# A change to a kernel

A Trainium2 kernel in raw Bass. Each change is traced through the code before it is run; then its result is given, and at the end why.

## The inputs

From the reference program:

~~~python
kernel_name = 'mk_macaron_d1_jaxref_r8_6e2d94'
~~~

The reference program's inputs, by name, type and shape:

~~~text
L0_attn_x: float32 [1, 2048, 128]
L0_attn_norm1_w: float32 [128]
L0_attn_norm1_b: float32 [128]
L0_attn_norm2_w: float32 [128]
L0_attn_norm2_b: float32 [128]
L0_attn_wq: float32 [128, 128]
L0_attn_wk: float32 [128, 128]
L0_attn_wv: float32 [128, 128]
L0_attn_wo: float32 [128, 128]
L0_attn_w1: float32 [512, 128]
L0_attn_b1: float32 [512]
L0_attn_w2: float32 [128, 512]
L0_attn_b2: float32 [128]
L0_attn_ls1: float32 [128]
L0_attn_ls2: float32 [128]
L0_ffn_Wr: float32 [128, 8]
L0_ffn_Wu: float32 [7, 128, 512]
L0_ffn_Wg: float32 [7, 128, 512]
L0_ffn_Wd: float32 [7, 512, 128]
L0_ffn_Wu_s: float32 [128, 512]
L0_ffn_Wg_s: float32 [128, 512]
L0_ffn_Wd_s: float32 [512, 128]
~~~

## The kernel

This version passes the check below. Parts that the changes do not touch are left out, as marked.

~~~python
import numpy as np
import concourse.bass as bass
from concourse import mybir
from contextlib import ExitStack
fp32 = mybir.dt.float32
bf16 = mybir.dt.bfloat16
u32 = mybir.dt.uint32
i32 = mybir.dt.int32
ALU = mybir.AluOpType
ACT = mybir.ActivationFunctionType
AX = mybir.AxisListType
P = 128
D = 128
SEQ = 2048
NT = SEQ // P
CH = 4
NCH = NT // CH
HID = 512
HC = HID // P
NE = 8
NX = NE - 1
NS = (SEQ + NX * (P - 1)) // P
PAST = NS * P
EPS = 1e-5
HEADS = 16
HD = D // HEADS
WINDOW = 125
NEG = -1e30
class Chain:
    def __init__(self, eng, sem):
        self.eng, self.sem, self.n = eng, sem, 0
    def mark(self, ins):
        self.n += 1
        ins.then_inc(self.sem, 1)
        return self.n
    def link(self, ins):
        self.eng.wait_ge(self.sem, self.mark(ins))
class Consts:
    IDENT = 0
    BEFORE = IDENT + P
    IOTA8 = BEFORE + P
    KTILE = IOTA8 + NE
    ITILE = KTILE + NT
    HALF = ITILE + NS * (NX - 1)
    WIDTH = HALF + NT
# ... lines 46 to 65 left out
class SharedExpert:
    def __init__(self, nc, ctx, tag, W, hT, x_sb, lo, hi, pU, pG, pY, sg):
        def sem(name):
            return ctx.enter_context(nc.semaphore(f"{tag}_shared_{name}"))
        self.W, self.hT, self.x_sb, self.pU, self.pG, self.pY, self.sg = W, hT, x_sb, pU, pG, pY, sg
        self.lo, self.n, self.steps = lo, hi - lo, (hi - lo) * HC
        self.bufs = min(2, hi - lo)
        self.aT = ctx.enter_context(nc.sbuf_tensor(f"{tag}_shared_aT", [P, self.bufs * HC, 512], fp32))
        self.up_done = sem("up_done")
        self.silu_done = sem("silu_done")
        self.a_ready = sem("a_ready")
        self.down_done = sem("down_done")
        self.added = sem("added")
    def rows(self, c):
        return slice(512 * (self.lo + c), 512 * (self.lo + c) + 512)
    def pe_up(self, pe, k):
        c, j = divmod(k, HC)
        if k >= 2:
            pe.wait_ge(self.a_ready, k - 1)
        pe.matmul(self.pG[k % 2], self.W.Wgs[:, P * j:P * j + P], self.hT[:, self.rows(c)], start=True, stop=True)
        pe.matmul(self.pU[k % 2], self.W.Wus[:, P * j:P * j + P], self.hT[:, self.rows(c)], start=True,
                  stop=True).then_inc(self.up_done, 1)
    def pe_down(self, pe, c):
        pe.wait_ge(self.a_ready, HC * c + HC)
        if c >= 1:
            pe.wait_ge(self.added, c)
        b = HC * (c % self.bufs)
        for t in range(CH):
            for j in range(HC):
                last = pe.matmul(self.pY[:, P * t:P * t + P], self.aT[:, b + j, P * t:P * t + P], self.W.Wds[:, j, :],
                                 start=j == 0, stop=j == HC - 1)
        last.then_inc(self.down_done, 1)
    def act_silu(self, act, k):
        act.wait_ge(self.up_done, k + 1)
        if k >= 2:
            act.wait_ge(self.a_ready, k - 1)
        act.activation(self.sg[:, k % 2, :], self.pG[k % 2], ACT.Silu).then_inc(self.silu_done, 1)
    def dve_mult(self, dve, k):
        c, j = divmod(k, HC)
        dve.wait_ge(self.silu_done, k + 1)
        if c >= self.bufs:
            dve.wait_ge(self.down_done, c - self.bufs + 1)
        dve.tensor_tensor(self.aT[:, HC * (c % self.bufs) + j, :], self.pU[k % 2], self.sg[:, k % 2, :], ALU.mult
                          ).then_inc(self.a_ready, 1)
    def dve_add(self, dve, c):
        dve.wait_ge(self.down_done, c + 1)
        x = self.x_sb[:, CH * (self.lo + c):CH * (self.lo + c) + CH, :]
        dve.scalar_tensor_tensor(x, self.pY.rearrange("p (t d) -> p t d", d=D), 0.5, x, ALU.mult, ALU.add
                                 ).then_inc(self.added, 1)
FRONT = 2
FRONT_STEPS = HC * FRONT + 2
BACK = NCH - 1
GATHERED_AHEAD = 1
def gather_results(pool, C, z, gathered, g):
    for t in range(CH * g, CH * g + CH):
        pool.indirect_dma_start(z[:, t, :], None, C.ys_dram,
                                bass.IndirectOffsetOnAxis(C.get_at[:, t:t + 1], 0)).then_inc(gathered[g], 16)
def moe(nc, C, W, x_sb, z, tag, x_in, x_out):
    first = x_in is not None
    NORM_FROM = 0 if first else NCH - 1
    ctx = ExitStack()
    with ctx:
        def sb(name, shape, dt=fp32):
            return ctx.enter_context(nc.sbuf_tensor(f"{tag}_{name}", shape, dt))
        def sem(name):
            return ctx.enter_context(nc.semaphore(f"{tag}_{name}"))
        bank = [ctx.enter_context(nc.psum_tensor(f"{tag}_bank{k}", [P, 512], fp32)) for k in range(8)]
# ... lines 133 to 162 left out
        ys = sb("ys", [P, 4, D])
        shared = SharedExpert(nc, ctx, tag, W, hT, x_sb, 0, BACK if first else NCH, [b[:, :] for b in pU], [b[:, :] for b in pG],
                              pY[0][:, :], sg)
        s_x = [sem(f"x_loaded{g}") for g in range(NCH)]
        s_v = sem("dve_chain")
        s_vareps = sem("var_ready")
# ... lines 169 to 199 left out
        def _(sp):
            if first:
                for g in range(NCH):
                    sp.dma_start(x_sb[:, CH * g:CH * g + CH, :],
                                 x_in.rearrange("(t p) d -> p t d", p=P)[:, CH * g:CH * g + CH, :]
# ... lines 205 to 210 left out
            for i in range(NS):
                sp.wait_ge(e_y, i + 1)
                sp.dma_start(ys_rows[:, i, :], ys[:, i % 4, :]).then_inc(s_ys[i % 4], 16)
            if not first:
                out_rows = x_out.rearrange("(t p) d -> p t d", p=P)
                for g in range(NCH):
                    sp.wait_ge(combined, CH * (g + 1))
                    sp.dma_start(out_rows[:, CH * g:CH * g + CH, :], x_sb[:, CH * g:CH * g + CH, :]
                                 ).then_inc(s_out, 16)
                sp.wait_ge(s_out, 16 * NCH)
        @block.gpsimd
        def _(pool):
            pool.wait_ge(C.s_const, 16)
            for g in range(NORM_FROM, NCH):
                pool.wait_ge(s_vareps, g - NORM_FROM + 1)
                pool.tensor_tensor(rstd[:, CH * g:CH * g + CH], mv[:, CH * g:CH * g + CH, 1],
                                   C.c[:, Consts.HALF:Consts.HALF + CH], ALU.pow).then_inc(s_rstd, 1)
            if first:
                pool.wait_ge(C.s_zeroed, 16 * 2)
            pool.wait_ge(s_put_at, 1)
            for t in range(NT):
                pool.indirect_dma_start(C.hs_dram, bass.IndirectOffsetOnAxis(put_at[:, t:t + 1], 0),
                                        h[:, t, :], None).then_inc(s_scat, 16)
            for k in range(4):
                pool.wait_ge(s_ys[k], 16 * len(range(k, NS, 4)))
            for g in range(GATHERED_AHEAD if first else NCH):
                gather_results(pool, C, z, gathered, g)
        @block.scalar
        def _(act):
            if first:
                C.load_consts(act)
            def evac_hT(n):
                g = NORM_FROM + n
                act.wait_ge(s_tr, n + 1)
                act.activation(hT[:, 512 * g:512 * g + 512], [pX, pAT][g % 2][:, :], ACT.Copy).then_inc(s_hT, 1)
            if first:
                evac_hT(0)
                evac_hT(1)
                shared.act_silu(act, 0)
                evac_hT(2)
                shared.act_silu(act, 1)
                evac_hT(3)
            else:
                shared.act_silu(act, 0)
                evac_hT(0)
                shared.act_silu(act, 1)
            act.wait_ge(s_ex_in, 1)
            act.activation(ex[:, :, :], lg[:, :, :], ACT.Exp).then_inc(s_ex, 1)
            for k in range(2, FRONT_STEPS):
                shared.act_silu(act, k)
            def evac_xsT(i):
                act.wait_ge(e_tr, i + 1)
                act.activation(xsT[:, i % 2, :], pX[:, 0:P], ACT.Copy).then_inc(e_xsT, 1)
            def store_y(i):
                act.wait_ge(e_dn, i + 1)
                if i >= 4:
                    act.wait_ge(s_ys[i % 4], 16 * (i // 4))
                act.activation(ys[:, i % 4, :], pY[i % 2][:, 0:P], ACT.Copy).then_inc(e_y, 1)
            evac_xsT(0)
            evac_xsT(1)
            for i in range(NS):
                act.wait_ge(e_up, i + 1)
                if i >= 2:
                    act.wait_ge(e_a, i - 1)
                else:
                    act.wait_ge(shared.a_ready, FRONT_STEPS)
                act.activation(sg[:, i % 2, :], pG[i % 2][:, :], ACT.Silu).then_inc(e_silu, 1)
                if i >= 2:
                    store_y(i - 2)
                if i + 2 < NS:
                    evac_xsT(i + 2)
            store_y(NS - 2)
            store_y(NS - 1)
            act.wait_ge(e_a, NS)
            for k in range(FRONT_STEPS, shared.steps):
                shared.act_silu(act, k)
        @block.vector
        def _(dve):
            ch = Chain(dve, s_v)
            if first:
                C.make_consts(nc, dve)
            dve.memset(ones8[:, :], 1.0)
            dve.memset(onehot[:, NT, :], 0.0)
            def statistics(g):
                if first:
                    dve.wait_ge(s_x[g], 16)
                for t in range(CH * g, CH * g + CH):
                    last = dve.bn_stats(stats[:, t, :], x_sb[:, t, :])
                ch.link(last)
                for t in range(CH * g, CH * g + CH):
                    last = dve.bn_aggr(mv[:, t, :], stats[:, t, :])
                ch.link(last)
                dve.tensor_scalar(mv[:, CH * g:CH * g + CH, 1], mv[:, CH * g:CH * g + CH, 1], EPS, None,
                                  ALU.add).then_inc(s_vareps, 1)
            def normalize(g):
                dve.wait_ge(s_rstd, g - NORM_FROM + 1)
                for t in range(CH * g, CH * g + CH):
                    dve.tensor_scalar(h[:, t, :], x_sb[:, t, :], mv[:, t, 0:1], rstd[:, t:t + 1],
                                      ALU.subtract, ALU.mult).then_inc(s_h, 1)
            statistics(NORM_FROM)
            for g in range(NORM_FROM, NCH):
                if g + 1 < NCH:
                    statistics(g + 1)
                normalize(g)
            plog = pR[:, 0:NT * NE].rearrange("p (t e) -> p t e", e=NE)
            dve.wait_ge(s_lg, 1)
            ch.link(dve.tensor_reduce(top[:, :], plog, AX.X, ALU.max))
            dve.tensor_tensor(lg[:, :, :], plog, top[:, :].unsqueeze(2).to_broadcast([P, NT, NE]),
                              ALU.subtract).then_inc(s_ex_in, 1)
            dve.wait_ge(s_ex_in, 1)
            ch.link(dve.tensor_scalar(cnt[:, :, :].rearrange("p e t -> p (e t)"),
                                      lg[:, :, :].rearrange("p t e -> p (t e)"), 0.0, -float(NE),
                                      ALU.is_ge, ALU.mult))
            cand = cnt[:, :, :].rearrange("p e t -> p (e t)").rearrange("p (t e) -> p t e", e=NE)
            iota = C.c[:, Consts.IOTA8:Consts.IOTA8 + NE].unsqueeze(1).to_broadcast([P, NT, NE])
            ch.link(dve.tensor_tensor(cand, cand, iota, ALU.add))
            ch.link(dve.tensor_reduce(top[:, :], cand, AX.X, ALU.min))
            ch.link(dve.tensor_scalar(top[:, :], top[:, :], float(NE), None, ALU.add))
            dve.tensor_tensor(onehot[:, 0:NT, :], iota, top[:, :].unsqueeze(2).to_broadcast([P, NT, NE]),
                              ALU.is_equal).then_inc(s_oh, 1)
            dve.wait_ge(s_ex, 1)
            ch.link(dve.tensor_reduce(prob[:, :], ex[:, :, :], AX.X, ALU.add))
            ch.link(dve.reciprocal(prob[:, :], prob[:, :]))
            shared.dve_mult(dve, 0)
            shared.dve_mult(dve, 1)
            ranks = pR[:, 256:256 + (NT + 1) * NE].rearrange("p (t e) -> p t e", e=NE)
            dve.wait_ge(s_rank, 1)
            ch.link(dve.tensor_copy(tiles[:, :], ranks[:, NT, :]))
            ch.link(dve.tensor_tensor(cnt[:, :, :], tiles[:, :].unsqueeze(2).to_broadcast([P, NE, NT]),
                                      C.c[:, Consts.KTILE:Consts.KTILE + NT].unsqueeze(1).to_broadcast([P, NE, NT]),
                                      ALU.is_gt))
            ch.link(dve.tensor_reduce(tiles[:, :], cnt[:, :, :], AX.X, ALU.add))
            ch.link(dve.tensor_tensor_scan(ends[:, :], ones8[:, :], tiles[:, :], 0.0, ALU.mult, ALU.add))
            ch.link(dve.tensor_tensor(base[:, :], ends[:, :], tiles[:, :], ALU.subtract))
            ch.link(dve.tensor_scalar(base[:, :], base[:, :], float(P), None, ALU.mult))
            ch.link(dve.memset(base[:, NX:NE], float(PAST)))
            ch.link(dve.tensor_tensor(ex[:, :, :], ranks[:, 0:NT, :],
                                      base[:, :].unsqueeze(1).to_broadcast([P, NT, NE]), ALU.add))
            ch.link(dve.tensor_tensor(ex[:, :, :], ex[:, :, :], onehot[:, 0:NT, :], ALU.mult))
            ch.link(dve.tensor_reduce(slot[:, :], ex[:, :, :], AX.X, ALU.add))
            dve.tensor_copy(put_at[:, :], slot[:, :]).then_inc(s_put_at, 1)
            ch.link(dve.tensor_scalar(get_at[:, :], slot[:, :], float(PAST), None, ALU.min))
            ch.link(dve.tensor_tensor(past[:, :, :],
                                      C.c[0:1, Consts.ITILE:Consts.HALF].rearrange("p (i e) -> p i e", e=NX - 1),
                                      ends[0:1, 0:NX - 1].unsqueeze(1).to_broadcast([1, NS, NX - 1]), ALU.is_ge))
            ch.link(dve.tensor_reduce(eidf[:, :], past[:, :, :], AX.X, ALU.add))
            dve.tensor_copy(eid[:, :], eidf[:, :]).then_inc(s_eid, 1)
            for k in range(2, FRONT_STEPS):
                shared.dve_mult(dve, k)
                if k % HC == 2 and k > HC:
                    shared.dve_add(dve, k // HC - 1)
            shared.dve_add(dve, FRONT - 1)
            def evac_eT(i):
                dve.wait_ge(e_at, i + 1)
                dve.tensor_copy(eT[:, i % 2, :, :], pAT[:, :].rearrange("p (c r) -> p c r", r=P)).then_inc(e_eT, 1)
            for i in range(NS):
                if i >= 2:
                    evac_eT(i - 2)
                dve.wait_ge(e_silu, i + 1)
                dve.tensor_tensor(a[:, i % 2, :], pU[i % 2][:, :], sg[:, i % 2, :], ALU.mult).then_inc(e_a, 1)
            evac_eT(NS - 2)
            evac_eT(NS - 1)
            def combine(g):
                dve.wait_ge(gathered[g], 16 * CH)
                dve.wait_ge(shared.added, g + 1)
                for t in range(CH * g, CH * g + CH):
                    dve.scalar_tensor_tensor(x_sb[:, t, :], z[:, t, :], prob[:, t:t + 1], x_sb[:, t, :],
                                             ALU.mult, ALU.add).then_inc(combined, 1)
            for k in range(FRONT_STEPS, shared.steps):
                shared.dve_mult(dve, k)
                if not first and k == HC * NCH - 1:
                    combine(0)
                if k % HC == 2 and k > HC * (FRONT + 1):
                    shared.dve_add(dve, k // HC - 1)
            if not first:
                combine(1)
                combine(2)
            shared.dve_add(dve, shared.n - 1)
            if not first:
                combine(3)
        @block.tensor
        def _(pe):
            ident = C.c[:, Consts.IDENT:Consts.IDENT + P]
            if first:
                pe.wait_ge(C.s_const, 16)
                pe.wait_ge(C.s_bits, 3)
            def turn(n):
                g = NORM_FROM + n
                pe.wait_ge(s_h, CH * n + CH)
                if n >= 2:
                    pe.wait_ge(s_hT, n - 1)
                for j in range(CH):
                    last = pe.transpose([pX, pAT][g % 2][:, P * j:P * j + P], h[:, CH * g + j, :], ident)
                last.then_inc(s_tr, 1)
            def logits(g):
                if g >= NORM_FROM:
                    pe.wait_ge(s_hT, g - NORM_FROM + 1)
                for t in range(CH * g, CH * g + CH):
                    last = pe.matmul(pR[:, NE * t:NE * t + NE], hT[:, P * t:P * t + P], W.Wr[:, :],
                                     start=True, stop=True)
                if g == NCH - 1:
                    last.then_inc(s_lg, 1)
            if first:
                turn(0)
                turn(1)
                pe.wait_ge(C.s_w[0], 16)
                logits(0)
                pe.wait_ge(C.s_w[1], 16 * 3)
                shared.pe_up(pe, 0)
                turn(2)
                logits(1)
                shared.pe_up(pe, 1)
                turn(3)
                logits(2)
            else:
                shared.pe_up(pe, 0)
                for g in range(NCH - 1):
                    logits(g)
                turn(0)
                shared.pe_up(pe, 1)
            logits(NCH - 1)
            def rank():
                pe.wait_ge(s_oh, 1)
                R = pR[:, 256:256 + (NT + 1) * NE]
                pe.matmul(R, C.before[:, :], onehot[:, :, :].rearrange("p t e -> p (t e)"), start=True, stop=False)
                for s in range(NT):
                    last = pe.matmul(R[:, NE * (s + 1):].rearrange("p (t e) -> p t e", e=NE), C.ones[:, :],
                                     onehot[:, s, :].unsqueeze(1).to_broadcast([P, NT - s, NE]),
                                     start=False, stop=s == NT - 1)
                last.then_inc(s_rank, 1)
            rank()
            for k in range(2, FRONT_STEPS):
                shared.pe_up(pe, k)
                if k % HC == 1:
                    shared.pe_down(pe, k // HC - 1)
            def expert_transpose(i):
                for k, (lo, hi) in enumerate(load_parts):
                    if i == lo:
                        pe.wait_ge(s_xs[k], 16)
                if i >= 1:
                    pe.wait_ge(e_xsT, i)
                pe.transpose(pX[:, 0:P], xs[:, i, :], ident).then_inc(e_tr, 1)
            expert = []
            def load_experts():
                regs = [pe.alloc_register(f"{tag}_expert{i}") for i in range(NS)]
                pe.load(regs, eid[0:1, 0:NS])
                expert.extend(pe.snap(x, donate=True, min_val=0, max_val=NX - 1) for x in regs)
            def expert_up(i):
                e = expert[i]
                pe.wait_ge(e_xsT, i + 1)
                if i >= 2:
                    pe.wait_ge(e_a, i - 1)
                else:
                    pe.wait_ge(shared.a_ready, FRONT_STEPS - 1 + i)
                pe.matmul(pG[i % 2][:, :], xsT[:, i % 2, :], W.Wg[:, bass.ds(e * HID, HID)], start=True, stop=True)
                pe.matmul(pU[i % 2][:, :], xsT[:, i % 2, :], W.Wu[:, bass.ds(e * HID, HID)], start=True,
                          stop=True).then_inc(e_up, 1)
            def expert_aT(i):
                pe.wait_ge(e_a, i + 1)
                if i >= 1:
                    pe.wait_ge(e_eT, i)
                for c in range(HC):
                    last = pe.transpose(pAT[:, P * c:P * c + P], a[:, i % 2, P * c:P * c + P], ident)
                last.then_inc(e_at, 1)
            def expert_down(i):
                e = expert[i]
                pe.wait_ge(e_eT, i + 1)
                if i >= 2:
                    pe.wait_ge(e_y, i - 1)
                for c in range(HC):
                    last = pe.matmul(pY[i % 2][:, 0:P], eT[:, i % 2, c, :], W.Wd[:, bass.ds(e * HID + c * P, P)],
                                     start=c == 0, stop=c == HC - 1)
                last.then_inc(e_dn, 1)
            pe.wait_ge(s_eid, 1)
            load_experts()
            pe.wait_ge(shared.added, FRONT)
            if first:
                pe.wait_ge(C.s_w[2], 16 * 3)
            expert_transpose(0)
            expert_transpose(1)
# ... lines 491 to 499 left out
            expert_down(NS - 1)
            for k in range(FRONT_STEPS, shared.steps):
                shared.pe_up(pe, k)
                if k % HC == 1:
                    pe.wait_ge(e_y, NS)
# ... lines 505 to 523 left out
SH = 2
SPT = HEADS // SH
NK = NT * SPT
LAG = 16
VALUES_AFTER = 2
MAX_AT, V_AT = 10.5, 16.0
OUT_AT = (-1, 2, 3)
NORM2_AT = (5.0, 7.0, 9.5)
NORM_AT = (-14, -10, -7)
TURN_AT = (0, 0.2, 2.5, 2.5)
PROJ_AT = ((6, 7, 14, 15), (1.5, 2.5, 7, 8), (6, 7, 14, 15), (6, 7, 14, 15))
SPLIT_AT = ((9.2, 17.2, 0), (4.7, 10.2, 0), (9.2, 17.2, 0), (9.2, 17.2, 0))
MROW = HD * 6
Q_PARTS = (0, 0, 1, 1, 0, 2)
K_PARTS = (0, 1, 0, 1, 2, 0)
def attention_timeline():
# ... lines 540 to 544 left out
    for t in range(NT):
# ... lines 546 to 551 left out
        for s in range(3):
            ev.append((done + OUT_AT[s], 3, ("out", t, s)))
        if t % CH == CH - 1 and t < NT - 1:
            c = t // CH
            for s in range(2):
                ev.append((done + NORM2_AT[s], 3, ("norm", c, 3 + s)))
            ev.append((done + NORM2_AT[2], 3, ("turn2", c)))
    for c in range(NCH):
        base = SPT * CH * (c - 1)
        for s in range(3):
            ev.append((base + (NORM_AT[s] if c else s - 3), 3, ("norm", c, s)))
        ev.append((base + TURN_AT[c], 3, ("turn", c)))
        for s, at in enumerate(PROJ_AT[c]):
            ev.append((base + at, 3, ("proj", c, s)))
        for which in range(2):
# ... lines 567 to 570 left out
            free = base + LAG + 1 + SPT * which
            ev.append((max(ready, free) if c else base + 27 - 0.1 * which, 3, ("stack", c, which)))
    ev.sort(key=lambda e: e[:2])
    return [e[2] for e in ev]
def attention(nc, A, C, W, x_sb, z):
    ctx = ExitStack()
    with ctx:
        def sb(name, shape, dt=fp32):
            return ctx.enter_context(nc.sbuf_tensor(f"att_{name}", shape, dt))
        def sem(name):
            return ctx.enter_context(nc.semaphore(f"att_{name}"))
        pS = [ctx.enter_context(nc.psum_tensor(f"att_scores{k}", [P, SH, 2 * P], fp32)) for k in range(3)]
        pT = [ctx.enter_context(nc.psum_tensor(f"att_turned{k}", [P, SH, 2, P], fp32)) for k in range(3)]
        pO = ctx.enter_context(nc.psum_tensor("att_out", [P, 512], fp32))
        pM = ctx.enter_context(nc.psum_tensor("att_jobs", [P, 512], fp32))
        def flat_bank(p):
            return p[:, :, :].rearrange("p i k -> p (i k)") if len(p.shape) == 3 else \
                p[:, :, :, :].rearrange("p i s k -> p (i s k)")
        sg = sb("shared_sg", [P, 2, HID])
        shared = SharedExpert(nc, ctx, "att", W, C.hT, x_sb, BACK, NCH, [flat_bank(pS[0]), flat_bank(pS[1])],
                              [flat_bank(pT[0]), flat_bank(pT[1])], flat_bank(pS[2]), sg)
        proj_bank = {("proj", 0, 1): flat_bank(pT[2]), ("proj", 0, 2): pO[:, :]}
# ... lines 593 to 638 left out
        splits = {e: n for n, e in enumerate(e for e in timeline if e[0] == "split")}
        first = timeline.index(("scores", 0))
        early, main = timeline[:first], timeline[first:]
        STACKED = 16 * len(Q_PARTS)
        def split_part(eng, ch, c, which, i):
# ... lines 644 to 658 left out
        def walk(events, does):
            for e in events:
                if e[0] in does:
                    does[e[0]](*e[1:])
        block = ctx.enter_context(nc.Block())
        @block.sync
        def _(sp):
            def load_rotary(c):
                for k, name in enumerate(("cos_table", "sin_table")):
                    sp.dma_start(rot[:, c % 2, k, :], A[name][:, 512 * c:512 * c + 512]).then_inc(s_rot[c % 2], 16)
            stack_fill = A["stack_fill"].bitcast(bf16)
            def fill(k):
                zero = stack_fill[0:1, :].rearrange("a (h n) -> a h n", n=512)
                ones = stack_fill[1:2, :].rearrange("a (h n) -> a h n", n=512)
                rest = P - MROW - 3
                sp.dma_start(qs[MROW:P, k, :, :], zero.to_broadcast([P - MROW, HEADS, 512])).then_inc(s_fill[k], 16)
                sp.dma_start(ks[MROW:MROW + 3, :, k, :], ones.to_broadcast([3, HEADS, 512])).then_inc(s_fill[k], 16)
                sp.dma_start(ks[MROW + 3:P, :, k, :], zero.to_broadcast([rest, HEADS, 512])).then_inc(s_fill[k], 16)
            def stack(c, which):
                sp.wait_ge(s_split[which], c + 1)
                if c >= 2 and which == 0:
                    sp.wait_ge(s_T, SPT * CH * (c - 1))
                    zero = stack_fill[0:1, :].rearrange("a (h n) -> a h n", n=512)
                    sp.dma_start(qs[MROW:MROW + 3, c % 2, :, :], zero.to_broadcast([3, HEADS, 512])
                                 ).then_inc(s_fill[c % 2], 16)
                if c >= 2 and which == 1:
                    sp.wait_ge(s_T, SPT * (CH * (c - 1) + 1))
                to = qs[:, c % 2, :, :] if which == 0 else ks[:, :, c % 2, :]
                for m, k in enumerate((Q_PARTS, K_PARTS)[which]):
                    sp.dma_start(to[HD * m:HD * m + HD, :, :], split[which][:, k, :]).then_inc(s_stack[which], 16)
                if which == (c > 0) and c + 2 < NCH:
                    load_rotary(c + 2)
            def max_rows(t):
                c, j = divmod(t, CH)
                sp.wait_ge(s_free, job[("max_turn", t)] + 1)
                for k in range(3):
                    sp.dma_start(qs[MROW + k:MROW + k + 1, c % 2, :, P * j:P * j + P],
                                 mrows[HEADS * k:HEADS * k + HEADS, t % 2, :]).then_inc(s_mr[t % 2], 16)
# ... lines 697 to 705 left out
            def norm(c, s):
                if s in (2, 4):
                    return
                norms[0] += 1
                pool.wait_ge(s_var, norms[0])
                pool.tensor_tensor(rstd[:, CH * c:CH * c + CH], mv[:, CH * c:CH * c + CH, 1],
                                   C.c[:, Consts.HALF:Consts.HALF + CH], ALU.pow).then_inc(s_rstd, 1)
            def do_split(c, which, i):
                if (c, which) != (0, 1):
                    split_part(pool, ch, c, which, i)
            def max_split(t):
                pool.wait_ge(s_max, HEADS * (t + 1))
                m, (p1, p2, p3) = mx[:, t % 4, :], (mparts[:, t % 2, HEADS * k:HEADS * k + HEADS] for k in range(3))
                ch.link(pool.tensor_copy(p1, m))
                ch.link(pool.tensor_tensor(mrest[:, :], m, p1, ALU.subtract))
                ch.link(pool.tensor_copy(p2, mrest[:, :]))
                pool.tensor_tensor(p3, mrest[:, :], p2, ALU.subtract).then_inc(s_ms, 1)
# ... lines 723 to 730 left out
        def _(act):
            def turn(c):
                act.wait_ge(s_full, job[("turn", c)] + 1)
                act.activation(hT[:, 512 * c:512 * c + 512], pM[:, :], ACT.Identity,
                               scale=W.n1w[:, 0:1], bias=W.n1b[:, 0:1]).then_inc(s_free, 1)
            def v(t):
                act.wait_ge(s_full, job[("v", t)] + 1)
                if t >= 3:
                    act.wait_ge(s_PV, SPT * (t - 1))
                act.activation(va[:, t % 3, :, 0:HD], pM[:, 0:P].rearrange("p (h d) -> p h d", d=HD),
                               ACT.Copy).then_inc(s_free, 1)
            def max_turn(t):
                act.wait_ge(s_full, job[("max_turn", t)] + 1)
                if t >= 2:
                    act.wait_ge(s_mr[t % 2], 48 * (t // 2))
                act.activation(mrows[:, t % 2, :], pM[:, 0:P // 2].bitcast(bf16)[0:3 * HEADS, :], ACT.Copy
                               ).then_inc(s_free, 1)
            def out(t, s):
                if s == 0:
                    act.wait_ge(s_PV, SPT * (t + 1))
                    if t >= 1:
                        act.wait_ge(s_full, job[("out", t - 1, 0)] + 1)
                    act.activation(oT[:, :, :], pO[:, :].rearrange("p (s q) -> p s q", q=P), ACT.Copy
                                   ).then_inc(s_oe, 1)
                if s == 1:
                    act.wait_ge(s_full, job[("out", t, 1)] + 1)
                    act.activation(oo[:, :], pM[:, 0:P], ACT.Copy).then_inc(s_free, 1)
            def turned(k):
                act.wait_ge(s_T, k + 1)
                if k >= 4:
                    act.wait_ge(s_PV, k - 3)
                if k < SPT:
                    src, dst = pT[k % 3][:, :, 1, :], pt[:, k % 4, :, 1, :]
                else:
                    src, dst = pT[k % 3][:, :, :, :], pt[:, k % 4, :, :, :]
                act.activation(dst, src, ACT.Exp).then_inc(s_exp, 1)
            def turn2(c):
                act.wait_ge(s_full, job[("turn2", c)] + 1)
                act.activation(hT[:, 512 * c:512 * c + 512], pM[:, :], ACT.Identity,
                               scale=W.n2w[:, 0:1], bias=W.n2b[:, 0:1]).then_inc(s_free, 1)
            for k in range(HC):
                shared.act_silu(act, k)
            walk(early, {"turn": turn})
            act.wait_ge(s_va, 1)
# ... lines 775 to 777 left out
        def _(dve):
            ch = Chain(dve, s_v)
            norms = [0]
            def norm(c, s):
# ... lines 782 to 790 left out
                if s in (1, 2, 4):
                    dve.wait_ge(s_rstd, norms[0])
                    for t in range(lo, hi):
                        src, dst = (x_sb[:, t, :], z[:, t, :]) if s == 1 else (z[:, t, :], h[:, t, :])
                        last = dve.tensor_scalar(dst, src, mv[:, t, 0:1], rstd[:, t:t + 1],
                                                 ALU.subtract, ALU.mult)
# ... lines 797 to 800 left out
                if s == 3:
                    dve.wait_ge(s_free, job[("out", c * CH + CH - 1, 2)] + 1)
                src = x_sb if s == 0 else z
                for t in range(lo, hi):
                    last = dve.bn_stats(stats[:, t, :], src[:, t, :])
# ... lines 806 to 811 left out
            def proj(c, s):
                dve.wait_ge(s_full, job[("proj", c, s)] + 1)
                dve.wait_ge(s_rot[c % 2], 32 * (c // 2 + 1))
                if c >= 1:
                    dve.wait_ge(s_split[s // 2], c)
                src = proj_bank.get(("proj", c, s), pM[:, :])
                dve.scalar_tensor_tensor(part[:, s // 2, s % 2, :], src, HD ** -0.5 if s < 2 else 1.0,
                                         rot[:, c % 2, s % 2, :], ALU.mult, ALU.mult).then_inc(s_rope, 1)
                dve.wait_ge(s_rope, 4 * c + s + 1)
                dve.sem_inc(s_free, 1)
# ... lines 822 to 834 left out
            def scores(k):
                t = k // SPT
                dve.wait_ge(s_S, k + 1)
                for i in range(SH):
                    n = SH * k + i
                    head = n % HEADS
                    if n >= 4:
                        dve.wait_ge(s_max, n - 3)
                    if t >= 4 and head == 0:
                        dve.wait_ge(s_ms, t - 3)
                    keys = slice(0, 2 * P) if t else slice(P, 2 * P)
                    dve.tensor_tensor_reduce(junk[:, n % 4, keys], pS[k % 3][:, i, keys],
                                             C.masks32[:, keys], 1.0, -3e38, ALU.add, ALU.max,
                                             mx[:, t % 4, head:head + 1]).then_inc(s_max, 1)
            def do_split(c, which, i):
                if (c, which) == (0, 1):
                    split_part(dve, ch, c, which, i)
# ... lines 852 to 854 left out
            ch.link(dve.tensor_tensor(W.woT[:, :], W.woT[:, :], W.ls1[:, :], ALU.mult))
            shared.dve_mult(dve, 0)
            shared.dve_mult(dve, 1)
            norm(0, 0)
            shared.dve_mult(dve, 2)
            norm(0, 1)
            shared.dve_mult(dve, 3)
            norm(0, 2)
            rest = early[early.index(("norm", 0, 2)) + 1:]
# ... lines 864 to 870 left out
        def _(pe):
            ident = C.c[:, Consts.IDENT:Consts.IDENT + P]
            nth_norm = {}
            for e in timeline:
                if e[0] == "norm" and e[2] in (2, 4):
                    nth_norm[e[1], e[2]] = len(nth_norm) + 1
            def start(e):
                if e in proj_bank:
                    return
                if e == ("proj", 0, 3):
                    pe.wait_ge(s_free, job[("proj", 0, 0)] + 1)
                elif job[e] >= 1:
                    pe.wait_ge(s_free, job[e])
            def turn(c):
                start(("turn", c))
                pe.wait_ge(s_h, nth_norm[c, 2])
                for j in range(CH):
                    last = pe.transpose(pM[:, P * j:P * j + P], h[:, CH * c + j, :], ident)
                last.then_inc(s_full, 1)
            def turn2(c):
                start(("turn2", c))
                pe.wait_ge(s_h, nth_norm[c, 4])
                for j in range(CH):
                    last = pe.transpose(pM[:, P * j:P * j + P], h[:, CH * c + j, :], ident)
                last.then_inc(s_full, 1)
            def proj(c, s):
                start(("proj", c, s))
                pe.matmul(proj_bank.get(("proj", c, s), pM[:, :]), (W.wqT, W.wqrT, W.wkT, W.wkrT)[s][:, :], hT[:, 512 * c:512 * c + 512],
                          start=True, stop=True).then_inc(s_full, 1)
            def v(t):
                start(("v", t))
                pe.matmul(pM[:, 0:P], hT[:, P * t:P * t + P], W.wvT[:, :], start=True, stop=True
                          ).then_inc(s_full, 1)
            def max_turn(t):
                start(("max_turn", t))
                pe.wait_ge(s_ms, t + 1)
                pe.transpose(pM[:, 0:P // 2].bitcast(bf16)[0:3 * HEADS, :], mparts[:, t % 2, :], C.identb[:, :]
                             ).then_inc(s_full, 1)
            def out(t, s):
                start(("out", t, s))
                if s == 0:
                    pe.wait_ge(s_oe, t + 1)
                    for j in range(HEADS // 4):
                        last = pe.transpose(pM[:, P * j:P * j + P], oT[:, j, :], ident)
                    last.then_inc(s_full, 1)
                if s == 1:
                    pe.transpose(pM[:, 0:P], o[:, :], ident).then_inc(s_full, 1)
                if s == 2:
                    pe.matmul(pM[:, 0:P], oo[:, :], W.woT[:, :], start=True, stop=True).then_inc(s_full, 1)
            def key_tile(t):
                return slice(P * (t % (2 * CH)), P * (t % (2 * CH)) + P)
            def scores(k):
# ... lines 923 to 930 left out
                for i in range(SH):
# ... lines 932 to 935 left out
                    if t % (2 * CH):
                        last = pe.matmul(dst, q, keys[:, key_tile(t - 1).start:key_tile(t).stop], start=True, stop=True)
                    else:
                        if t:
                            pe.matmul(dst[:, 0:P], q, keys[:, key_tile(t - 1)], start=True, stop=True)
                        last = pe.matmul(dst[:, P:], q, keys[:, key_tile(t)], start=True, stop=True)
                last.then_inc(s_S, 1)
            def turned(k):
# ... lines 944 to 947 left out
                if k >= 3:
                    pe.wait_ge(s_exp, k - 2)
                sides = (0, 1) if t else (1,)
                dst = pT[k % 3]
                mask = C.masksT[:, :].rearrange("p (s q) -> p s q", q=P)[:, sides[0]:, :]
                pe.matmul(dst[:, :, sides[0]:, :], C.identb[:, :],
                          mask.unsqueeze(1).to_broadcast([P, SH, len(sides), P]), start=True, stop=False)
                for i in range(SH):
                    head = (SH * k + i) % HEADS
                    keys = ks[:, head, :, :].rearrange("p c n -> p (c n)")
                    for s in sides:
                        last = pe.matmul(dst[:, i, s, :], keys[:, key_tile(t - 1 + s)],
                                         qs[:, c % 2, head, P * j:P * j + P], start=False,
                                         stop=i == SH - 1 and s == 1)
                last.then_inc(s_T, 1)
            def values(k):
                t = k // SPT
                if k == 0:
                    pe.wait_ge(s_free, job[("v", 0)] + 1)
                if k % SPT == 0 and t >= 1:
                    pe.wait_ge(s_free, job[("v", t)] + 1)
                    pe.wait_ge(s_oe, t)
# ... lines 970 to 980 left out
            for k in range(HC):
                shared.pe_up(pe, k)
            pe.wait_ge(C.s_w2, 16 * C.N_W2)
            projected = early.index(("proj", 0, 3)) + 1
# ... lines 985 to 989 left out
def ffn(nc, C, W, x_sb, z):
    ctx = ExitStack()
    with ctx:
        def sb(name, shape, dt=fp32):
            return ctx.enter_context(nc.sbuf_tensor(f"ffn_{name}", shape, dt))
        def sem(name):
            return ctx.enter_context(nc.semaphore(f"ffn_{name}"))
        bank = [ctx.enter_context(nc.psum_tensor(f"ffn_bank{k}", [P, 512], fp32)) for k in range(8)]
# ... lines 998 to 1009 left out
        s_hT = sem("hT_ready")
        s_w = sem("w2_scaled")
        s_xz = sem("residual_ready")
        s_up = sem("up_done")
# ... lines 1014 to 1016 left out
        NK = NCH * HC
        norms = [NCH - 1] + list(range(NCH - 1))
        block = ctx.enter_context(nc.Block())
        @block.gpsimd
        def _(pool):
            ch = Chain(pool, s_p)
            def pow(n):
                lo = CH * norms[n]
                pool.wait_ge(s_var, n + 1)
                pool.tensor_tensor(rstd[:, lo:lo + CH], mv[:, lo:lo + CH, 1],
                                   C.c[:, Consts.HALF:Consts.HALF + CH], ALU.pow).then_inc(s_rstd, 1)
            def residual(g):
                xg = x_sb[:, CH * g:CH * g + CH, :]
                ch.link(pool.tensor_tensor(xg, xg, z[:, CH * g:CH * g + CH, :], ALU.add))
                pool.tensor_tensor(xg, xg, W.b2[:, :].unsqueeze(1).to_broadcast([P, CH, D]), ALU.add).then_inc(s_xz, 1)
# ... lines 1032 to 1041 left out
        def _(dve):
            ch = Chain(dve, s_v)
            def norm(n, src):
                layer_norm(dve, ch, src, stats, mv, h, s_var, s_rstd, rstd, CH * norms[n], CH * norms[n] + CH, n, s_h)
            norm(0, z)
            dve.tensor_tensor(W.w2T[:, :, :], W.w2T[:, :, :], W.ls2[:, :].unsqueeze(1).to_broadcast([P, HC, D]),
                              ALU.mult).then_inc(s_w, 1)
            for g in range(NCH):
                dve.wait_ge(s_dn, g + 1)
                dve.wait_ge(s_xz, g + 1)
                xg = x_sb[:, CH * g:CH * g + CH, :]
                dve.tensor_tensor(xg, pY[g % 2][:, :].rearrange("p (t d) -> p t d", d=D), xg, ALU.add).then_inc(s_add, 1)
                if g < NCH - 1:
                    dve.wait_ge(s_add, g + 1)
                    norm(g + 1, x_sb)
        @block.scalar
        def _(act):
            def turned(n):
                g = norms[n]
                act.wait_ge(s_tr, n + 1)
                if n == 0:
                    act.activation(hT[:, 512 * g:512 * g + 512], pT[n % 2][:, :], ACT.Identity,
                                   scale=W.n2w[:, 0:1], bias=W.n2b[:, 0:1]).then_inc(s_hT, 1)
                else:
                    act.activation(hT[:, 512 * g:512 * g + 512], pT[n % 2][:, :], ACT.Copy).then_inc(s_hT, 1)
            for k in range(NK):
# ... lines 1068 to 1072 left out
                if k == HC + 1:
                    turned(0)
                if g >= 2 and c == HC - 1:
                    turned(g - 1)
            turned(NCH - 1)
        @block.tensor
        def _(pe):
            ident = C.c[:, Consts.IDENT:Consts.IDENT + P]
            def turn(n):
                pe.wait_ge(s_h, CH * n + CH)
                if n >= 2:
                    pe.wait_ge(s_hT, n - 1)
                for j in range(CH):
                    last = pe.transpose(pT[n % 2][:, P * j:P * j + P], h[:, CH * norms[n] + j, :], ident)
                last.then_inc(s_tr, 1)
            def down(g):
                pe.wait_ge(s_g, HC * g + HC)
                if g == 0:
                    pe.wait_ge(s_w, 1)
                if g >= 2:
                    pe.wait_ge(s_add, g - 1)
                for j in range(CH):
                    for c in range(HC):
                        last = pe.matmul(pY[g % 2][:, P * j:P * j + P], fT[:, g % 2, c, P * j:P * j + P],
                                         W.w2T[:, c, :], start=c == 0, stop=c == HC - 1)
                last.then_inc(s_dn, 1)
            for g in range(NCH):
                if g == NCH - 1:
                    pe.wait_ge(s_hT, 1)
                for c in range(HC):
                    if g >= 1:
                        pe.wait_ge(s_g, HC * (g - 1) + c + 1)
                    pe.matmul(pF[c][:, :], W.w1T[:, P * c:P * c + P], hT[:, 512 * g:512 * g + 512],
                              start=True, stop=True).then_inc(s_up, 1)
                    if g == 1 and c == 1:
                        turn(0)
                if g >= 2:
# ... lines 1110 to 1114 left out
def store(nc, x_sb, x_out):
    with nc.semaphore("stored") as s_out, nc.Block() as block:
        @block.sync
        def _(sp):
            sp.dma_start(x_out.rearrange("(t p) d -> p t d", p=P), x_sb[:, :, :]).then_inc(s_out, 16)
            sp.wait_ge(s_out, 16)
class Shared:
    pass
def program(nc, A, out, upto="x3"):
    ctx = ExitStack()
    with ctx:
        def sb(name, shape, dt=fp32):
            return ctx.enter_context(nc.sbuf_tensor(name, shape, dt))
        def sem(name):
            return ctx.enter_context(nc.semaphore(name))
        C, W = Shared(), Shared()
        C.hs_dram = nc.dram_tensor("sorted_rows", [PAST + SEQ, D], fp32).ap()
        C.ys_dram = nc.dram_tensor("sorted_results", [PAST + P, D], fp32).ap()
        C.c = sb("consts", [P, Consts.WIDTH])
        C.before = sb("before", [P, P], bf16)
        C.ones = sb("ones", [P, P], bf16)
        C.s_const = sem("consts_loaded")
        C.s_w = [sem(f"{k}_weights_loaded") for k in ("router", "shared", "expert")]
        C.s_zero = sem("zeros_written")
        C.s_zeroed = sem("scratch_zeroed")
        C.s_bits = sem("bf16_consts_ready")
        x_sb = sb("x_rows", [P, NT, D])
        C.h = sb("h_rows", [P, NT, D])
        C.gathered = {tag: [sem(f"{tag}_gathered{g}") for g in range(NCH)] for tag in ("m1", "m2")}
        C.hT = sb("moe_hT", [P, SEQ])
        C.prob = sb("prob", [P, NT])
        C.get_at = sb("get_at", [P, NT], u32)
# ... lines 1147 to 1153 left out
        def load_consts(eng):
            eng.dma_start(C.c[:, :], A["const_table"]).then_inc(C.s_const, 16)
            eng.dma_start(C.masks32[:, :], A["mask_table"]).then_inc(C.s_mask, 16)
        def load_moe_weights(eng):
# ... lines 1158 to 1166 left out
            ):
                eng.dma_start(dst, src).then_inc(C.s_w[kind], 16)
            eng.wait_ge(C.s_zero, 1)
            for dst, n in ((C.hs_dram[0:PAST, :], NS), (C.ys_dram[PAST:PAST + P, :], 1)):
# ... lines 1171 to 1173 left out
            def row(name):
                return A[name].rearrange("(a n) -> a n", a=1).to_broadcast([P, D])
            def column(name):
                return A[name].rearrange("(p a) -> p a", a=1)
# ... lines 1178 to 1187 left out
        def make_consts(nc, dve):
            dve.memset(C.zeros[:, :, :], 0.0).then_inc(C.s_zero, 1)
            dve.wait_ge(C.s_const, 16)
            dve.tensor_copy(C.before[:, :], C.c[:, Consts.BEFORE:Consts.BEFORE + P]).then_inc(C.s_bits, 1)
            dve.memset(C.ones[:, :], 1.0).then_inc(C.s_bits, 1)
            dve.tensor_copy(C.identb[:, :], C.c[:, Consts.IDENT:Consts.IDENT + P])
            dve.wait_ge(C.s_mask, 16)
            dve.tensor_copy(C.masksT[:, :], C.masks32[:, 2 * P:4 * P]).then_inc(C.s_bits, 1)
        C.zeros = sb("zeros", [P, 1, D])
        C.s_mask = sem("masks_loaded")
        C.s_w2 = sem("block_weights_loaded")
        C.masks32 = sb("masks32", [P, 4 * P])
        C.masksT = sb("masksT", [P, 2 * P], bf16)
        C.identb = sb("identb", [P, P], bf16)
# ... lines 1202 to 1208 left out
        C.N_W2 = 16
        z = sb("z_rows", [P, NT, D])
        C.load_consts, C.load_moe_weights, C.load_block_weights, C.make_consts = (
            load_consts, load_moe_weights, load_block_weights, make_consts)
# ... lines 1213 to 1221 left out
_INS = ["L0_attn_x", "L0_attn_norm1_w", "L0_attn_norm1_b", "L0_attn_norm2_w", "L0_attn_norm2_b",
# ... lines 1223 to 1238 left out
def kernel(**inputs):
    import concourse.bacc as bacc
    from concourse.bass_utils import run_bass_kernel_spmd
    nc = bacc.Bacc("TRN2", target_bir_lowering=False, num_devices=1)
    arrays = inputs_for_launch(inputs)
    args = {n: nc.dram_tensor(n, a.shape, mybir.dt.from_np(a.dtype), kind="ExternalInput").ap()
            for n, a in arrays.items()}
    out = nc.dram_tensor("out", (1, SEQ, D), fp32, kind="ExternalOutput").ap()
    program(nc, args, out)
    r = run_bass_kernel_spmd(nc, [arrays], core_ids=[0])
    return r.results[0]["out"]
~~~

## The check

Each version is built for the chip and then run in the instruction-level simulator with its race detector on. The run must end, and the outputs must be finite and agree with the reference within bounds. A version can fail by a data race, a semaphore race, a deadlock, NaN or inf, wrong values, a read of memory that it has not written, or a refusal by the build. The simulator fills memory that was never written with NaN and refuses most reads of bytes that still belong to an earlier tile. The race detector takes semaphore waits and drains, with what follows from them, as order. Queue order serves between TensorE's matmuls and transposes, except in the row-tile case below; on another engine it does not order a compute instruction's write after an earlier compute instruction's read, whatever the distance. It also counts as data races, when nothing orders them, two engines on one PSUM bank and 32-partition quadrant, reads included; two matmuls from different row tiles of one tiling mode into one bank and quadrant; and two Pool instructions in which different Q7 cores both read or both write the same 16 partitions, the cores being counted from each operand's start partition. A wait on an engine's compute instruction covers its earlier compute instructions. Most reads of SBUF or PSUM bytes last written under another tensor's name are refused, padding included.

## Change 1, to the kernel above

~~~diff
--- before.py
+++ after.py
@@ -243,20 +243,11 @@
                 g = NORM_FROM + n
                 act.wait_ge(s_tr, n + 1)
                 act.activation(hT[:, 512 * g:512 * g + 512], [pX, pAT][g % 2][:, :], ACT.Copy).then_inc(s_hT, 1)
-            if first:
-                evac_hT(0)
-                evac_hT(1)
-                shared.act_silu(act, 0)
-                evac_hT(2)
-                shared.act_silu(act, 1)
-                evac_hT(3)
-            else:
-                shared.act_silu(act, 0)
-                evac_hT(0)
-                shared.act_silu(act, 1)
+            for n in range(NCH - NORM_FROM):
+                evac_hT(n)
             act.wait_ge(s_ex_in, 1)
             act.activation(ex[:, :, :], lg[:, :, :], ACT.Exp).then_inc(s_ex, 1)
-            for k in range(2, FRONT_STEPS):
+            for k in range(FRONT_STEPS):
                 shared.act_silu(act, k)
             def evac_xsT(i):
                 act.wait_ge(e_tr, i + 1)
@@ -332,7 +323,6 @@
             ch.link(dve.tensor_reduce(prob[:, :], ex[:, :, :], AX.X, ALU.add))
             ch.link(dve.reciprocal(prob[:, :], prob[:, :]))
             shared.dve_mult(dve, 0)
-            shared.dve_mult(dve, 1)
             ranks = pR[:, 256:256 + (NT + 1) * NE].rearrange("p (t e) -> p t e", e=NE)
             dve.wait_ge(s_rank, 1)
             ch.link(dve.tensor_copy(tiles[:, :], ranks[:, NT, :]))
@@ -355,7 +345,7 @@
                                       ends[0:1, 0:NX - 1].unsqueeze(1).to_broadcast([1, NS, NX - 1]), ALU.is_ge))
             ch.link(dve.tensor_reduce(eidf[:, :], past[:, :, :], AX.X, ALU.add))
             dve.tensor_copy(eid[:, :], eidf[:, :]).then_inc(s_eid, 1)
-            for k in range(2, FRONT_STEPS):
+            for k in range(1, FRONT_STEPS):
                 shared.dve_mult(dve, k)
                 if k % HC == 2 and k > HC:
                     shared.dve_add(dve, k // HC - 1)
@@ -415,20 +405,18 @@
                 turn(1)
                 pe.wait_ge(C.s_w[0], 16)
                 logits(0)
-                pe.wait_ge(C.s_w[1], 16 * 3)
-                shared.pe_up(pe, 0)
                 turn(2)
                 logits(1)
-                shared.pe_up(pe, 1)
                 turn(3)
-                logits(2)
             else:
-                shared.pe_up(pe, 0)
-                for g in range(NCH - 1):
-                    logits(g)
+                logits(0)
+                logits(1)
                 turn(0)
-                shared.pe_up(pe, 1)
-            logits(NCH - 1)
+            logits(2)
+            logits(3)
+            if first:
+                pe.wait_ge(C.s_w[1], 16 * 3)
+            shared.pe_up(pe, 0)
             def rank():
                 pe.wait_ge(s_oh, 1)
                 R = pR[:, 256:256 + (NT + 1) * NE]
@@ -439,9 +427,9 @@
                                      start=False, stop=s == NT - 1)
                 last.then_inc(s_rank, 1)
             rank()
-            for k in range(2, FRONT_STEPS):
+            for k in range(1, FRONT_STEPS):
                 shared.pe_up(pe, k)
-                if k % HC == 1:
+                if k % HC == 1 and k > HC:
                     shared.pe_down(pe, k // HC - 1)
             def expert_transpose(i):
                 for k, (lo, hi) in enumerate(load_parts):
~~~

### Trace

**Step 1. The hunks.**
- ACT, front: the interleaved `evac_hT` and `act_silu(0/1)` become a plain loop `for n in range(NCH - NORM_FROM): evac_hT(n)`, then Exp, then `act_silu(k)` for k = 0..9. Touches pX, pAT, hT, pG, sg, `s_tr`, `s_hT`, `up_done`, `silu_done`.
- DVE, before the ranks: `dve_mult(1)` is removed; `dve_mult(0)` stays.
- DVE, after `eid`: the loop starts at 1. Touches pU[1], sg[1], aT, `a_ready`.
- PE, front: `pe_up(0)` moves after the last `logits`, `pe_up(1)` leaves the front, and the `C.s_w[1]` wait moves with `pe_up(0)`. For the second call, `turn(0)` comes before `logits(2)`.
- PE, after `rank()`: the loop starts at 1 and `pe_down` gains `k > HC`.

**Step 2. Loop indices.** FRONT = 2 and HC = 4, so FRONT_STEPS = 10. The PE order of steps is 0, then 1..9. `k % HC == 1` holds at k = 1, 5, 9, and `k > HC` drops 1, leaving `pe_down(0)` at 5 and `pe_down(1)` at 9. The old range from 2 gave the same two calls. On DVE, `k % HC == 2 and k > HC` fires only at 6, giving `dve_add(0)`; `dve_add(1)` follows the loop. Each step from 0 to 9 occurs once on PE, ACT and DVE, in order, so `up_done`, `silu_done` and `a_ready` all reach 10, which is what `act.wait_ge(shared.a_ready, FRONT_STEPS)` asks for.

**Step 3. evac_hT and the turns, first call.** NORM_FROM = 0, so n = 0..3. PE: `turn(0)`, `turn(1)`, `logits(0)` (waits `s_hT` 1), `turn(2)` (waits `s_hT` 1), `logits(1)` (`s_hT` 2), `turn(3)` (`s_hT` 2), `logits(2)` (3), `logits(3)` (4). ACT evacuates 0, 1, 2, 3 with waits `s_tr` 1, 2, 3, 4. Could PE wait on an evacuation that ACT cannot reach? ACT now has nothing between evacuations, and evacuation 2 needs only `turn(2)`, which needs `s_hT` 1. pX is rewritten by `turn(2)` only after evacuation 0, and pAT by `turn(3)` only after evacuation 1. Both banks stay ordered.

**Step 4. The same, second call.** NORM_FROM = 3, so one evacuation, g = 3, through pAT. PE runs `logits(0)`, `logits(1)`, which take no `s_hT` wait because g < 3, then `turn(0)`, which waits `s_h` for 4, then `logits(2)`, and `logits(3)`, which waits `s_hT` 1. ACT waits `s_tr` 1 first. DVE's `normalize(3)` needs only `s_rstd`, posted by Pool after `s_vareps` 1. No shared step is in this chain. `logits(0..2)` read hT chunks 0 to 2, and the one evacuation writes 1536:2048, so there is no overlap.

**Step 5. Do weights and hT exist for the moved `pe_up(0)`?** It reads `W.Wgs`, `W.Wus` and `hT[:, 0:512]`. In the first call `pe.wait_ge(C.s_w[1], 16 * 3)` stands directly ahead, and the `s_hT` 4 wait covers chunk 0. `logits(0)` still follows `C.s_w[0]`. In the second call the old code issued `pe_up(0)` as PE's first instruction with no wait; the new position is only later, so whatever preceded the block still precedes it.

**Step 6. Deadlock around `rank()`.** Chain: DVE posts `s_ex_in` after `s_lg`; `s_lg` comes from `logits(3)`, still the last logits, with g == NCH - 1. PE then issues `pe_up(0)`, which needs no DVE or ACT step (k < 2), and waits `s_oh` in `rank`. ACT meets `s_ex_in`, posts `s_ex`, then `act_silu(0)` meets `up_done` 1. DVE posts `s_oh` before waiting `s_ex`, then `dve_mult(0)` needs `silu_done` 1. That holds, since `pe_up(0)` is ahead of `rank`. Would a leftover `dve_mult(1)` here have hung? It would need `pe_up(1)`, which follows `rank`, but rank itself needs only `s_oh`, already posted; in any case it was removed. DVE then waits `s_rank` 1 and proceeds.

**Step 7. Steps 1 and 2 after rank.** PE `pe_up(1)` writes pG[1], pU[1] with no wait, their first use in the call. `pe_up(2)` waits `a_ready` 1, given by `dve_mult(0)`, which DVE issues before `s_rank`. It protects pG[0]/pU[0]: `a_ready` 1 follows `silu_done` 1, so ACT's read of pG[0] is ordered too. ACT `act_silu(2)` waits `a_ready` 1 before rewriting sg[0]; `act_silu(1)` writes sg[1] fresh. DVE reaches `dve_mult(1)` after `eid`, with `silu_done` 2. `pe_up(3)` waits `a_ready` 2, a DVE step that waits on nothing later from PE.

**Step 8. Does the bank of pR collide?** The allocation lines are left out, and pU, pG, pY, pX, pAT and pR outnumber eight banks if each is its own (2+2+2+1+1+1 = 9), so some pair may share. Could the share now matter? The old order had steps 0 and 1 in pG/pU live while logits and ranks lived in pR, and steps 0 and 1 interleaved with pX/pAT turns. The new order narrows those overlaps: only step 0 is live through rank, and step 1 starts after it. Step 1's first write to pG[1]/pU[1] now comes after `rank`, while DVE may still read pR. If pR were one of those, the old `logits(2)`, `logits(3)` would have overwritten unread step 1 data, which `dve_mult(1)` read after them. So pR is neither. pY[0] is first written by `pe_down(0)` at k = 5, after `pe_up(5)`; it waits `a_ready` 4, past DVE's pR reads, which precede `dve_mult(1)`.

**Step 9. DVE reading pR against PE rank writes.** `plog` reads finish before `s_oh`, since the `is_equal` instruction follows them on DVE and a wait on it covers earlier ones; `rank` waits `s_oh`. The ranks reads follow `s_rank`.

**Step 10. ex and prob.** Exp writes `ex` after `s_ex_in`; DVE reduces it after `s_ex` and overwrites it after its `ch.link` chain. Moving silu behind Exp touches none of this. The Trainium skill's ScalarE page prices table switches in time only, so regrouping Silu after Exp changes no value.

**Step 11. Later reuse.** `expert_transpose(0)` writes pX, last read by evacuation 2, covered by `s_hT` 4 (first call); `expert_aT` writes pAT likewise after evacuation 3. `expert_up(0)` waits `a_ready` 9 and `expert_up(1)` waits 10, both unchanged totals. In the attention block `SharedExpert` has its own semaphores. The left-out loop lines 491 to 499 are not altered.

**Step 12. Weighing.** No fault was found. The riskiest new access is `pe_up(1)` into pG[1]/pU[1] behind `rank()`, while DVE is held at `s_rank`; it is their first use in the call. The later reuse is closed by `pe.wait_ge(self.a_ready, k - 1)`. The forecast is that the version passes.

Verdict before the run: it passes the check (chance of passing: 95 in 100).

### Result

The version passed the check.

## Why change 1 passed

A near version read memory that it had not written, or went out of bounds:

~~~text
RuntimeError: Attempt to read data for sbuf tensor m1_shared_aT (id: 65) accessed memory that's uninitialized
~~~

From that version to this one:

~~~diff
--- before.py
+++ after.py
@@ -430,5 +430,5 @@
             for k in range(1, FRONT_STEPS):
                 shared.pe_up(pe, k)
-                if k % HC == 1:
+                if k % HC == 1 and k > HC:
                     shared.pe_down(pe, k // HC - 1)
             def expert_transpose(i):
~~~

The easiest place to break is PE's loop, whose range now starts at 1. `k % HC == 1` is true at k = 1, and `k // HC - 1` is then -1. Change 1 also adds `and k > HC`, which skips that trip; only k = 5 and k = 9 call `pe_down`, with c = 0 and c = 1.

The near version lacks only that condition. `pe_down(-1)` waits for `a_ready` at `HC * c + HC`, that is 0, so nothing holds it. In the first call `bufs` is `min(2, 3)` = 2, so `b = HC * (-1 % 2)` = 4, and the matmuls read `aT` slots 4 to 7. Step 4 is the first to write slot 4, and PE issues it later, so those slots are unwritten. The message names this tensor, `m1_shared_aT`, as uninitialized. The rule is the checker's: it refuses most reads of memory never written, this matmul's among them. The index comes from the code.

The extra `down_done` increment would also have let `dve_add(1)` pass before `pe_down(1)` (not run); `dve_add(0)` stays behind `pe_down(0)`, because `dve_mult(6)` ahead of it needs `pe_up(6)`, which PE issues after `pe_down(0)`.

The remaining order holds. `pe_up(0)` stands before `rank()` and waits for no `a_ready`, so `dve_mult(0)` can finish before `s_rank`; `pe_up(2)` waits for `a_ready` 1 before reusing pG[0]/pU[0].

On a chip. No chip run of this version is shown, and a pass in the simulator leaves that open.

The trace in hindsight. The forecast was right. Step 2 decided the index question: it recounted 1, 5, 9 and dropped 1. It did not follow what the dropped call would do, c = -1 with a wait for 0, and step 12 named `pe_up(1)` as the riskiest access instead.

Step 10 is too strong in "prices table switches in time only": the Trainium skill's ScalarE page also warns that a function missing from the active set gives wrong results without a fault, normally prevented by a load the compiler back end places.

Step 8 leans on left-out bank allocation, and step 7's "their first use in the call" rests on it too. Step 8's reason also fails for pG[1]: `dve_mult(1)` reads pU[1] and sg, and only `act_silu(1)` reads pG[1]. The pass settles, for the simulator, the bank-sharing and deadlock doubts.

To carry over. When a loop's start is lowered, evaluate every guarded call in its body at the new first index; a derived index of -1 can make a wait vacuous and wrap a modulo to an unwritten buffer slot.
